# A change to a kernel

A Trainium2 kernel in Tile for eight cores. Each change is traced through the code before it is run; then its result is given, and at the end why.

## The inputs

From the reference program:

~~~python
kernel_name = 'mk_sandwich_d1_jaxref_r8_72153a'
~~~

The reference program's inputs, by name, type and shape, before any split over the cores:

~~~text
L0_attn_x: bfloat16 [2, 2048, 128]
L0_attn_wq: bfloat16 [128, 1024]
L0_attn_wk_down: bfloat16 [128, 64]
L0_attn_wv_down: bfloat16 [128, 64]
L0_attn_wk_up: bfloat16 [32, 128]
L0_attn_wv_up: bfloat16 [32, 128]
L0_attn_wo: bfloat16 [1024, 128]
L0_ffn_w1_w: bfloat16 [512, 128]
L0_ffn_w1_s: bfloat16 [512]
L0_ffn_w2_w: bfloat16 [512, 128]
L0_ffn_w2_s: bfloat16 [512]
L0_ffn_h1_w: bfloat16 [512, 512]
L0_ffn_h1_s: bfloat16 [512]
L0_ffn_h2_w: bfloat16 [512, 512]
L0_ffn_h2_s: bfloat16 [512]
L0_ffn_w3_w: bfloat16 [128, 512]
L0_ffn_w3_s: bfloat16 [128]
~~~

## The kernel

This version passes the check below.

~~~python
import numpy as np
import concourse.bass as bass
import concourse.tile as tile
from concourse import mybir
from concourse.libnrt import PhysicalAddress, get_dma_mask_from_physical, logical_to_physical_core_id
ACT = mybir.ActivationFunctionType
ALU = mybir.AluOpType
F32 = mybir.dt.float32
BF16 = mybir.dt.bfloat16
EPS = 1e-5
SCALE = 128.0 ** -0.5
def _mask(src, dst):
    return 0xFFFF if src == dst else get_dma_mask_from_physical(src, dst)
def _phys(arm, r):
    return logical_to_physical_core_id(arm.logical - arm.logical % 8 + r, arm.node_id_4)
def root_of(arm):
    dst = _phys(arm, 0)
    return PhysicalAddress.from_phys(dst, node_id=arm.node_id_4), _mask(_phys(arm, arm.logical % 8), dst)
def total_inc(arm):
    return sum(_mask(_phys(arm, r), _phys(arm, 0)).bit_count() for r in range(8))
def input_shard_spec():
    return {"L0_attn_x": ("core_a", None, None)}
def kernel(tc, ins, outs):
    nc = tc.nc
    V, S, G, PE = nc.vector, nc.scalar, nc.gpsimd, nc.tensor
    out = outs[0]
    x = ins["L0_attn_x"]
    import contextlib
    st = contextlib.ExitStack()
    with st:
        cp = st.enter_context(tc.sbuf_pool(name="const", bufs=1))
        wk = st.enter_context(tc.sbuf_pool(name="work", bufs=2))
        pp = st.enter_context(tc.sbuf_pool(name="probs", bufs=6))
        ps_stack = contextlib.ExitStack()
        ps_v = st.enter_context(tc.psum_pool(name="ps_v", bufs=1))
        ps_m = st.enter_context(tc.psum_pool(name="ps_m", bufs=3))
        ps_s = ps_stack.enter_context(tc.psum_pool(name="ps_s", bufs=2))
        def const(shape, dt, name):
            return cp.tile(shape, dt, name=name)
        def misc(shape, dt):
            return ps_m.tile(shape, dt, name="misc", tag="misc")
        x_sb = [const([128, 4, 128], BF16, f"x{j}") for j in range(4)]
        xv = x[0].rearrange("(j p c) d -> j p c d", j=4, p=128)
        wq_sb = const([128, 1024], BF16, "wq")
        wkd = const([128, 64], BF16, "wkd")
        wvd = const([128, 64], BF16, "wvd")
        wku = const([32, 128], BF16, "wku")
        wvu = const([32, 128], BF16, "wvu")
        wo_sb = const([128, 8, 128], BF16, "wo")
        nc.scalar.dma_start(out=wq_sb[:], in_=ins["L0_attn_wq"][:, :])
        nc.sync.dma_start(out=x_sb[0][:], in_=xv[0])
        nc.sync.dma_start(out=x_sb[1][:], in_=xv[1])
        nc.scalar.dma_start(out=wku[:], in_=ins["L0_attn_wk_up"][:, :])
        nc.sync.dma_start(out=wkd[:], in_=ins["L0_attn_wk_down"][:, :])
        nc.sync.dma_start(out=wvd[:], in_=ins["L0_attn_wv_down"][:, :])
        wn, sc = {}, {}
        for n in ("w1", "w2", "h1", "h2"):
            sc[n] = const([128, 4], BF16, f"{n}s")
            nc.sync.dma_start(out=sc[n][:], in_=ins[f"L0_ffn_{n}_s"].rearrange("(p t) -> p t", t=4))
        s3 = const([128, 1], BF16, "s3")
        nc.sync.dma_start(out=s3[:], in_=ins["L0_ffn_w3_s"].rearrange("(p t) -> p t", t=1))
        nc.sync.dma_start(out=x_sb[2][:], in_=xv[2])
        nc.sync.dma_start(out=x_sb[3][:], in_=xv[3])
        nc.sync.dma_start(out=wvu[:], in_=ins["L0_attn_wv_up"][:, :])
        nc.sync.dma_start(out=wo_sb[:], in_=ins["L0_attn_wo"].rearrange("(h e) d -> e h d", e=128))
        for n in ("w1", "w2", "h1", "h2"):
            src = ins[f"L0_ffn_{n}_w"]
            wn[n] = const([128, 4, src.shape[1]], BF16, f"{n}n")
            nc.sync.dma_start(out=wn[n][:], in_=src.rearrange("(p t) i -> p t i", t=4))
        w3n = const([128, 512], BF16, "w3n")
        nc.sync.dma_start(out=w3n[:], in_=ins["L0_ffn_w3_w"][:, :])
        order = tc.manual_schedule(engines={mybir.EngineType.PE, mybir.EngineType.Activation,
                                            mybir.EngineType.DVE, mybir.EngineType.Pool})
        order.__enter__()
        cpe = PE.snap(PE.partition_id() % 4, min_val=0, max_val=3)
        heat_ps = ps_v.tile([128, 512], F32, name="pv")
        def heat(k, n=512):
            for _ in range(k):
                PE.matmul(heat_ps[:, 0:n].rearrange("p (a q) -> p a q", q=128), lhsT=ident[:],
                          rhs=ident[:, None, :].to_broadcast([128, n // 128, 128]), start=True, stop=True)
        ident = const([128, 128], BF16, "ident")
        nhalf = const([128, 4], F32, "nhalf")
        epst = const([128, 1], F32, "epst")
        wk4 = const([128, 2, 2, 32], BF16, "wk4")
        wqk = const([128, 4, 2, 2, 32], BF16, "wqk")
        warm = const([128, 2], F32, "warm")
        KT = [const([128, 512], BF16, f"KT{j}") for j in range(4)]
        QT = [const([128, 4, 128], BF16, f"QT{j}") for j in range(4)]
        VL = [const([128, 4, 2, 33], BF16, f"VL{j}") for j in range(4)]
        dg = [[const([128, 2, 4, 128], BF16, f"dg{a}{t}") for t in range(4)] for a in range(2)]
        mask4 = const([128, 4, 32], BF16, "mask4")
        mask = const([128, 32], BF16, "mask")
        gat = const([128, 4, 8, 128], BF16, "gat")
        res = const([128, 4, 128], BF16, "res")
        V.memset(ident[:], 1.0)
        V.memset(epst[:], EPS)
        S.activation(warm[:, 0:1], epst[:], ACT.Sqrt)
        G.affine_select(out=ident[:], in_=ident[:], compare_op=ALU.is_equal, fill=0.0,
                        base=0, pattern=[[-1, 128]], channel_multiplier=1)
        V.memset(mask4[:], 1.0)
        V.memset(nhalf[:], -0.5)
        V.memset(wk4[:], 0.0)
        for t in range(1, 4):
            V.memset(dg[0][t][:, :, :, 0:32 * t], 0.0)
        cidx = V.snap(V.partition_id() % 4, min_val=0, max_val=3)
        def late_consts():
            G.memset(wqk[:].bitcast(F32), 0.0)
            for j in range(4):
                G.memset(VL[j][:, :, :, 32:33], 1.0)
            for cp_ in range(4):
                blk = mask4[32 * cp_:32 * cp_ + 32]
                G.affine_select(out=blk, in_=blk, compare_op=ALU.is_ge, fill=0.0,
                                base=-cp_, pattern=[[1, 4], [4, 32]], channel_multiplier=-4)
        def late_memsets():
            for t in range(1, 4):
                G.memset(dg[1][t][:].bitcast(F32)[:, :, :, 0:16 * t], 0.0)
        def gat_memset(j):
            G.memset(gat[:, j].bitcast(F32), 0.0)
        wkuT = const([128, 32], BF16, "wkuT")
        wqT = const([128, 8, 128], BF16, "wqT")
        def wq_trans(hh):
            t = misc([128, 4, 128], BF16)
            for h in range(4):
                PE.transpose(t[:, h, :], wq_sb[:, (4 * hh + h) * 128:(4 * hh + h + 1) * 128], ident[:])
            S.copy(wqT[:, 4 * hh:4 * hh + 4, :], t[:])
        def wku_trans():
            t = misc([128, 512], BF16)
            PE.transpose(t[:, 0:32], wku[:], ident[0:32, 0:32])
            V.tensor_copy(wkuT[:], t[:, 0:32])
        def wqk_mm():
            t = misc([128, 2, 4, 32], F32)
            for h in range(8):
                PE.matmul(t[:, h // 4, h % 4, :], lhsT=wqT[:, h, :], rhs=wkuT[:], start=True, stop=True)
            S.copy(wqk[:, :, :, 0, :], t[:].rearrange("p g r l -> p r g l"))
        wvuT = const([128, 32], BF16, "wvuT")
        wvo = const([128, 2, 128], BF16, "wvo")
        def prep_wvo():
            t = misc([128, 512], BF16)
            PE.transpose(t[:, 0:32], wvu[:], ident[0:32, 0:32])
            yield
            V.tensor_copy(wvuT[:], t[:, 0:32])
            yield
            t = misc([128, 2, 128], F32)
            for h in range(8):
                g, r = h // 4, h % 4
                PE.matmul(t[32 * r:32 * r + 32, g, :], lhsT=wvuT[:], rhs=wo_sb[:, h, :], start=True, stop=True)
            yield
            m = wk.tile([128, 2], F32, name="wvom")
            V.tensor_reduce(m[:], t[:], axis=mybir.AxisListType.X, op=ALU.add)
            V.tensor_scalar(m[:], m[:], -1.0 / 128, None, op0=ALU.mult)
            for g in range(2):
                V.tensor_scalar(wvo[:, g, :], t[:, g, :], m[:, g:g + 1], None, op0=ALU.add)
            yield
        wT = {n: const([128, 4, 128], BF16, f"{n}T") for n in ("w1", "w2", "w3")}
        for n in ("h1", "h2"):
            wT[n] = const([128, 4, 4, 128], BF16, f"{n}T")
        dgw = {n: const([128, 4, 128], BF16, f"dg_{n}") for n in ("w1", "w2", "h1", "h2")}
        dgw["w3"] = const([128, 128], BF16, "dg_w3")
        cen = const([128, 128], BF16, "cen_w3")
        w2sh = const([128, 4], BF16, "w2sh")
        def diag(n, ts=range(4)):
            if n == "w3":
                G.tensor_tensor(dgw[n][:], ident[:], s3[:].to_broadcast([128, 128]), op=ALU.mult)
                G.memset(cen[:], -1.0 / 128)
                G.tensor_tensor(cen[:], cen[:], s3[:].to_broadcast([128, 128]), op=ALU.mult)
                return
            if n == "w2" and 0 in ts:
                G.tensor_scalar(w2sh[:], sc[n][:], 0.5, None, op0=ALU.mult)
            sv = w2sh if n == "w2" else sc[n]
            for t in ts:
                G.tensor_tensor(dgw[n][:, t, :], ident[:], sv[:, t:t + 1].to_broadcast([128, 128]), op=ALU.mult)
        def prep_ffn(n):
            if n == "w3":
                t = misc([128, 4, 128], F32)
                wv = w3n[:].rearrange("d (p t) -> d t p", t=4)
                for ti in range(4):
                    PE.matmul(t[:, ti, :], lhsT=wv[:, ti, :], rhs=dgw[n][:], start=True, stop=False)
                    PE.matmul(t[:, ti, :], lhsT=wv[:, ti, :], rhs=cen[:], start=False, stop=True)
                yield
                V.tensor_copy(wT[n][:], t[:])
                yield
            elif n in ("w1", "w2"):
                t = misc([128, 4, 128], F32)
                for to in range(4):
                    PE.matmul(t[:, to, :], lhsT=wn[n][:, to, :], rhs=dgw[n][:, to, :], start=True, stop=True)
                yield
                V.tensor_copy(wT[n][:], t[:])
                yield
            else:
                for ti in range(4):
                    t = misc([128, 4, 128], F32)
                    for to in range(4):
                        wv = wn[n][:, to, :].rearrange("o (p t) -> o t p", t=4)
                        PE.matmul(t[:, to, :], lhsT=wv[:, ti, :], rhs=dgw[n][:, to, :], start=True, stop=True)
                    yield
                    V.tensor_copy(wT[n][:, ti], t[:])
                yield
        def rstd_of(var_ap, n, nm):
            r = wk.tile([128, n], F32, name=f"r_{nm}")
            e = wk.tile([128, n], F32, name=f"e_{nm}")
            V.tensor_scalar(e[:], var_ap, EPS, None, op0=ALU.add)
            G.tensor_tensor(r[:], e[:], nhalf[:, 0:n], op=ALU.pow)
            return r
        st0 = [const([128, 4, 6], F32, f"stt{j}") for j in range(4)]
        mv0 = [const([128, 4, 2], F32, f"mv0{j}") for j in range(4)]
        r0 = [const([128, 4], F32, f"r0{j}") for j in range(4)]
        xns = [const([128, 4, 128], BF16, f"xn{j}") for j in range(4)]
        xnTs = [const([128, 4, 4, 32], BF16, f"xnT{j}") for j in range(4)]
        def bn(j, cs):
            for c in cs:
                V.bn_stats(st0[j][:, c, :], x_sb[j][:, c, :])
        def aggr(j):
            for c in range(4):
                V.bn_aggr(mv0[j][:, c, :], st0[j][:, c, :])
        def sqrt_rstd(j):
            S.activation(r0[j][:], mv0[j][:, :, 1], ACT.Sqrt, bias=epst[:, 0:1])
        def norm(j):
            for c in range(4):
                V.tensor_scalar(xns[j][:, c, :], x_sb[j][:, c, :], mv0[j][:, c, 0:1], r0[j][:, c:c + 1],
                                op0=ALU.subtract, op1=ALU.mult)
        def trans(j):
            tp = misc([128, 4, 128], BF16)
            for c in range(4):
                PE.transpose(tp[:, c, :], xns[j][:, c, :], ident[:])
            return tp
        def put_xnT(j, tp):
            V.tensor_copy(xnTs[j][:], tp[:].rearrange("d c (t p) -> d t c p", t=4))
        def kproj(j):
            kp = misc([128, 512], F32)
            PE.matmul(kp[:], lhsT=wk4[:].rearrange("p a b l -> p (a b l)"),
                      rhs=xnTs[j][:].rearrange("d t c p -> d (t c p)"), start=True, stop=True)
            return kp
        def qproj(j, split=False):
            qp = misc([128, 4, 128], F32)
            qb = misc([128, 4, 128], F32) if split else qp
            for r_ in range(4):
                PE.matmul((qp if r_ < 2 else qb)[:, r_, :].rearrange("p (t i) -> p t i", t=4),
                          lhsT=wqk[:, r_].rearrange("p a b l -> p (a b l)"),
                          rhs=xnTs[j][:, :, bass.ds(cpe, 1), :].rearrange("d t o p -> d t (o p)"),
                          start=True, stop=True)
            return qp, qb
        def put_qt(j, qp, qb):
            if qp is not qb:
                S.copy(QT[j][:, 2:4], qb[:, 2:4])
                V.tensor_copy(QT[j][:, 0:2], qp[:, 0:2])
            else:
                V.tensor_copy(QT[j][:], qp[:])
        def vproj(j):
            vp = misc([128, 4, 2, 32], F32)
            for t in range(4):
                PE.matmul(vp[:, t].rearrange("k g l -> k (g l)"), lhsT=xnTs[j][:, t].rearrange("d c p -> d (c p)"),
                          rhs=wvd[:], start=True, stop=True)
            return vp
        def put_vl(j, vp):
            V.tensor_copy(VL[j][:, :, :, 0:32], vp[:])
        def pool_rstd(j):
            e = wk.tile([128, 4], F32, name="e_ln0")
            V.tensor_scalar(e[:], mv0[j][:, :, 1], EPS, None, op0=ALU.add)
            G.tensor_tensor(r0[j][:], e[:], nhalf[:], op=ALU.pow)
        def chunk_stats(j):
            bn(j, range(4))
            yield
            aggr(j)
            pool_rstd(j)
            yield
            yield
            norm(j)
        def chunk_proj(j):
            tp = trans(j)
            yield
            put_xnT(j, tp)
            yield
            qq = qproj(j)
            yield
            put_qt(j, *qq)
            kp = kproj(j)
            yield
            V.tensor_copy(KT[j][:], kp[:])
            vp = vproj(j)
            yield
            put_vl(j, vp)
            yield
        x2s = [const([128, 128], F32, f"x2_{j}") for j in range(4)]
        xfT = [const([128, 128], BF16, f"xfT{j}") for j in range(4)]
        def stats(src, nm):
            s6 = wk.tile([128, 6], F32, name="s6")
            mv = wk.tile([128, 2], F32, name=f"mv{nm}")
            V.bn_stats(s6[:], src)
            V.bn_aggr(mv[:], s6[:])
            return mv, rstd_of(mv[:, 1:2], 1, nm)
        def post(j):
            on = ons[j]
            tp = misc([128, 2, 128], BF16)
            for g in range(2):
                PE.transpose(tp[:, g, :], on[:, 4 * g:4 * g + 4, :].rearrange("q r l -> q (r l)"), ident[:])
            yield
            onT = wk.tile([128, 2, 128], BF16, name="onT")
            V.tensor_copy(onT[:], tp[:])
            yield
            ap_ = misc([128, 128], F32)
            for g in range(2):
                PE.matmul(ap_[:], lhsT=onT[:, g, :], rhs=wvo[:, g, :], start=(g == 0), stop=(g == 1))
            yield
            _, r = stats(ap_[:], "ln1")
            yield
            V.scalar_tensor_tensor(x2s[j][:], ap_[:], r[:, 0:1],
                                   x_sb[j][:, bass.ds(cidx, 1), :].rearrange("p o d -> p (o d)"),
                                   op0=ALU.mult, op1=ALU.add)
            mv, r = stats(x2s[j][:], "ln2")
            yield
            xf = wk.tile([128, 128], BF16, name="xf")
            V.tensor_scalar(xf[:], x2s[j][:], mv[:, 0:1], r[:, 0:1], op0=ALU.subtract, op1=ALU.mult)
            yield
            tp = misc([128, 128], BF16)
            PE.transpose(tp[:], xf[:], ident[:])
            yield
            V.tensor_copy(xfT[j][:], tp[:])
            yield
        hA = [const([128, 4, 128], BF16, f"hA{j}") for j in range(4)]
        def ffn1(j):
            pa = misc([128, 4, 128], F32)
            for t in range(4):
                PE.matmul(pa[:, t, :], lhsT=wT["w1"][:, t, :], rhs=xfT[j][:], start=True, stop=True)
            yield
            pb = misc([128, 4, 128], F32)
            for t in range(4):
                PE.matmul(pb[:, t, :], lhsT=wT["w2"][:, t, :], rhs=xfT[j][:], start=True, stop=True)
            th = wk.tile([128, 4, 128], F32, name="th")
            S.activation(th[:], pa[:], ACT.Tanh, scale=0.5)
            yield
            u = wk.tile([128, 4, 128], F32, name="u")
            V.scalar_tensor_tensor(u[:], th[:], 1.0, pa[:], op0=ALU.add, op1=ALU.mult)
            V.tensor_tensor(hA[j][:], u[:], pb[:], op=ALU.mult)
            yield
        tail_pool = []
        def big():
            return tail_pool[0].tile([128, 4, 128], F32, name="big")
        hG = {}
        def hid_mm(n, j, src, ph):
            for to in range(4):
                for ti in range(4):
                    PE.matmul(ph[:, to, :], lhsT=wT[n][:, ti, to, :], rhs=src[:, ti, :],
                              start=(ti == 0), stop=(ti == 3))
        def hid_gelu(n, j, ph):
            hG[n, j] = wk.tile([128, 4, 128], BF16, name=f"g{n}")
            S.activation(hG[n, j][:], ph[:], ACT.Gelu)
        def out_mm(j):
            pf = misc([128, 128], F32)
            for ti in range(4):
                PE.matmul(pf[:], lhsT=hG["h2", j][:, ti, :], rhs=wT["w3"][:, ti, :], start=(ti == 0), stop=(ti == 3))
            return pf
        def out_stats(pf):
            return stats(pf[:], "ln3")[1]
        def out_res(j, pf, r):
            V.scalar_tensor_tensor(res[:, j, :], pf[:], r[:, 0:1], x2s[j][:], op0=ALU.mult, op1=ALU.add)
        def hid_split(n, src):
            pa, pb = big(), big()
            ph = [pa[:, 0, :], pa[:, 1, :], pb[:, 0, :], pb[:, 1, :]]
            def mm(to, ti):
                PE.matmul(ph[to], lhsT=wT[n][:, ti, to, :], rhs=src[:, ti, :],
                          start=(ti == 0 and to % 2 == 0), stop=(ti == 3), skip_group_check=True)
            for ti in range(2):
                for to in range(4):
                    mm(to, ti)
            for to in range(4):
                for ti in range(2, 4):
                    mm(to, ti)
            g = const([128, 4, 128], BF16, f"last{n}")
            S.activation(g[:, 0:2], pa[:, 0:2], ACT.Gelu)
            S.activation(g[:, 2:4], pb[:, 0:2], ACT.Gelu)
            return g
        steps = []
        for j in range(4):
            dt = [(j, j, t, True) for t in range(4)]
            ot = [(j, k, t, False) for k in range(j) for t in range(4)]
            seq = ot[:4] + [e for p in zip(dt, ot[4:8]) for e in p] + ot[8:] if j > 1 else ot + dt
            steps += [(*e, i == 0, i == len(seq) - 1) for i, e in enumerate(seq)]
        N = len(steps)
        sps, Ps, pvs, ons = {}, {}, {}, {}
        def emit_s(n):
            j, jk, t, diag, first, last = steps[n]
            q0 = 32 * t if diag else 0
            w = 4 * (128 - q0)
            sps[n] = ps_s.tile([128, 2, 512], F32, name="sps")
            for g in range(2):
                PE.matmul(sps[n][:, g, 0:w], lhsT=KT[jk][64 * g:64 * g + 64, t * 128:(t + 1) * 128],
                          rhs=QT[j][64 * g:64 * g + 64, :, q0:128], start=True, stop=True)
        def emit_exp(n):
            j, jk, t, diag, first, last = steps[n]
            q0 = 32 * t if diag else 0
            w = 4 * (128 - q0)
            P = dg[j % 2][t] if diag else pp.tile([128, 2, 4, 128], BF16, name="P")
            Ps[n] = P
            S.activation(P[:, :, :, q0:128], sps[n][:, :, 0:w].rearrange("k g (r q) -> k g r q", r=4),
                         ACT.Exp, scale=SCALE)
            if diag:
                pm = P[:, :, :, q0:q0 + 32].rearrange("k g r q -> k (g r) q")
                G.tensor_tensor(pm, pm, mask[:, None, :].to_broadcast([128, 8, 32]), op=ALU.mult)
        def emit_pv(n):
            j, jk, t, diag, first, last = steps[n]
            if first:
                pvs[j] = ps_v.tile([128, 512], F32, name="pv")
            pvt = pvs[j]
            pv = pvt[:, 0:264].rearrange("p (h e) -> p h e", h=8)
            for h in range(8):
                g, r = h // 4, h % 4
                PE.matmul(pv[:, h, :], lhsT=Ps[n][:, g, r, :], rhs=VL[jk][:, t, g, :],
                          start=(first and h == 0), stop=last, skip_group_check=True)
            PE.matmul(pvt[:, 264:392], lhsT=ident[:], rhs=ident[:], start=False, stop=True, skip_group_check=True)
            if last:
                rc = wk.tile([128, 8], F32, name="rc")
                V.reciprocal(rc[:], pv[:, :, 32])
                on = const([128, 8, 32], BF16, f"on{j}")
                V.tensor_tensor(on[:], pv[:, :, 0:32], rc[:, :, None].to_broadcast([128, 8, 32]), op=ALU.mult)
                ons[j] = on
        def run(g):
            for _ in g:
                pass
        def chain(*gs):
            for g in gs:
                yield from g
        def call(f, *a):
            f(*a)
            yield
        def blanks(k):
            for _ in range(k):
                yield
        def U(f, *a):
            return lambda: f(*a)
        late_consts()
        late_memsets()
        heat(2)
        bn(0, range(4))
        aggr(0)
        sqrt_rstd(0)
        wq_trans(0)
        bn(1, [0])
        V.reciprocal(r0[0][:], r0[0][:])
        V.tensor_copy(wk4[:, :, 0, :], wkd[:].rearrange("p (g l) -> p g l", g=2))
        diag("w1")
        wq_trans(1)
        wku_trans()
        norm(0)
        heat(1, 256)
        wqk_mm()
        S.activation(warm[:, 1:2], epst[:], ACT.Exp)
        bn(1, [1, 2])
        tp = trans(0)
        put_xnT(0, tp)
        heat(1, 256)
        bn(1, [3])
        kp = kproj(0)
        aggr(1)
        V.tensor_copy(KT[0][:, 0:256], kp[:, 0:256])
        qq = qproj(0, True)
        put_qt(0, *qq)
        S.copy(KT[0][:, 256:512], kp[:, 256:512])
        pool_rstd(1)
        emit_s(0)
        emit_s(1)
        vp = vproj(0)
        put_vl(0, vp)
        norm(1)
        V.tensor_copy(mask[:], mask4[:, bass.ds(cidx, 1), :].rearrange("p o q -> p (o q)"))
        heat(1)
        tp = trans(1)
        put_xnT(1, tp)
        heat(1)
        def first_proj():
            qq = qproj(1, True)
            yield
            put_qt(1, *qq)
            kp = kproj(1)
            yield
            V.tensor_copy(KT[1][:], kp[:])
            vp = vproj(1)
            yield
            put_vl(1, vp)
        start = {n: [] for n in range(N)}
        start[0] += [first_proj()]
        start[1] += [chunk_stats(2)]
        start[4] += [prep_wvo(), call(diag, "w2")]
        start[5] += [chunk_proj(2), call(diag, "h1", range(2))]
        start[6] += [call(diag, "h1", range(2, 4))]
        start[8] += [chunk_stats(3)]
        start[9] += [prep_ffn("w1")]
        start[11] += [prep_ffn("w2")]
        start[12] += [chunk_proj(3), call(diag, "h2", range(2))]
        start[13] += [call(diag, "h2", range(2, 4))]
        start[18] += [prep_ffn("h1")]
        start[20] += [call(diag, "w3")]
        start[25] += [prep_ffn("h2")]
        start[31] += [prep_ffn("w3")]
        for j in range(4):
            start[24 + j] += [call(gat_memset, j)]
        pending = []
        active = []
        for n in range(N):
            emit_exp(n)
            if n + 2 < N:
                emit_s(n + 2)
            while pending and n >= pending[0] + (2 if steps[pending[0]][3] or steps[pending[0]][4] else 1):
                m = pending.pop(0)
                emit_pv(m)
                if steps[m][5]:
                    j = steps[m][0]
                    active.insert(0, chain(blanks(1), post(j), ffn1(j)))
            pending.append(n)
            active += start[n]
            active = [g for g in active if next(g, "end") != "end"]
        lat = dict(enumerate(active))
        while lat:
            for j in list(lat):
                if next(lat[j], "end") == "end":
                    del lat[j]
        ph = {}
        for j in range(2):
            ph[j] = misc([128, 4, 128], F32)
            hid_mm("h1", j, hA[j], ph[j])
        for m in pending:
            emit_pv(m)
        ps_stack.close()
        with tc.collective(replica_groups=[list(range(8))], shared_outs=[gat[:]], sems=4) as cc:
            tail_pool.append(st.enter_context(tc.psum_pool(name="ps_t", bufs=4)))
            p3 = post(3)
            hid_gelu("h1", 0, ph[0])
            hid_gelu("h1", 1, ph[1])
            ph[2] = big()
            hid_mm("h1", 2, hA[2], ph[2])
            next(p3)
            hid_gelu("h1", 2, ph[2])
            next(p3)
            next(p3)
            next(p3)
            q = {}
            for j in range(2):
                q[j] = big()
                hid_mm("h2", j, hG["h1", j], q[j])
                hid_gelu("h2", j, q[j])
            pf, r3 = {}, {}
            next(p3)
            pf[0] = out_mm(0)
            next(p3)
            r3[0] = out_stats(pf[0])
            run(p3)
            pa = big()
            for t in range(4):
                PE.matmul(pa[:, t, :], lhsT=wT["w1"][:, t, :], rhs=xfT[3][:], start=True, stop=True)
            pb = big()
            for t in range(4):
                PE.matmul(pb[:, t, :], lhsT=wT["w2"][:, t, :], rhs=xfT[3][:], start=True, stop=True)
            th = wk.tile([128, 4, 128], F32, name="th")
            u = wk.tile([128, 4, 128], F32, name="u")
            for i in range(2):
                hs = slice(2 * i, 2 * i + 2)
                S.activation(th[:, hs], pa[:, hs], ACT.Tanh, scale=0.5)
            for i in range(2):
                hs = slice(2 * i, 2 * i + 2)
                V.scalar_tensor_tensor(u[:, hs], th[:, hs], 1.0, pa[:, hs], op0=ALU.add, op1=ALU.mult)
                V.tensor_tensor(hA[3][:, hs], u[:, hs], pb[:, hs], op=ALU.mult)
            out_res(0, pf[0], r3[0])
            q[2] = big()
            hid_mm("h2", 2, hG["h1", 2], q[2])
            hid_gelu("h2", 2, q[2])
            pf[1] = out_mm(1)
            r3[1] = out_stats(pf[1])
            g1 = hid_split("h1", hA[3])
            pf[2] = out_mm(2)
            out_res(1, pf[1], r3[1])
            r3[2] = out_stats(pf[2])
            hG["h2", 3] = hid_split("h2", g1)
            out_res(2, pf[2], r3[2])
            pf[3] = out_mm(3)
            r3[3] = out_stats(pf[3])
            out_res(3, pf[3], r3[3])
            order.__exit__(None, None, None)
            for j in range(4):
                for arm in tc.SwitchCoreId([mybir.EngineType.Pool]):
                    rank = arm.logical % 8
                    root, emask = root_of(arm)
                    cc.remote_dma(gat[:, j, rank, :], res[:, j, :], remote_sem=cc.sems[j],
                                  pid=root.pnc, routing_id=root.rid, dma_engine_mask=emask)
                    if rank == 0:
                        cc.wait_inc(cc.sems[j], total_inc(arm), acquire=[gat[:, j]])
            for j in range(4):
                nc.sync.dma_start(
                    out=out.rearrange("b (j i c) d -> j i b (c d)", j=4, i=128)[j],
                    in_=gat[:, j].rearrange("i (b c) d -> i b (c d)", b=2))
~~~

## The check

Each version is built for the chip and then run in the instruction-level simulator with its race detector on. The run must end, and the outputs must be finite and agree with the reference within bounds. A version can fail by a data race, a semaphore race, a deadlock, NaN or inf, wrong values, a read of memory that it has not written, or a refusal by the build. The simulator fills memory that was never written with NaN and refuses most reads of bytes that still belong to an earlier tile. Tile gives a tile its slot at its first write; tiles of one tag take their slots in the order in which the code first writes them, while other ready work may be reordered; a deadlock over slots is found when the kernel is built.

## Change 1, to the kernel above

~~~diff
--- before.py
+++ after.py
@@ -9,6 +9,7 @@
 BF16 = mybir.dt.bfloat16
 EPS = 1e-5
 SCALE = 128.0 ** -0.5
+MASKED = -30000.0
 def _mask(src, dst):
     return 0xFFFF if src == dst else get_dma_mask_from_physical(src, dst)
 def _phys(arm, r):
@@ -72,7 +73,6 @@
         order = tc.manual_schedule(engines={mybir.EngineType.PE, mybir.EngineType.Activation,
                                             mybir.EngineType.DVE, mybir.EngineType.Pool})
         order.__enter__()
-        cpe = PE.snap(PE.partition_id() % 4, min_val=0, max_val=3)
         heat_ps = ps_v.tile([128, 512], F32, name="pv")
         def heat(k, n=512):
             for _ in range(k):
@@ -88,8 +88,8 @@
         QT = [const([128, 4, 128], BF16, f"QT{j}") for j in range(4)]
         VL = [const([128, 4, 2, 33], BF16, f"VL{j}") for j in range(4)]
         dg = [[const([128, 2, 4, 128], BF16, f"dg{a}{t}") for t in range(4)] for a in range(2)]
-        mask4 = const([128, 4, 32], BF16, "mask4")
-        mask = const([128, 32], BF16, "mask")
+        mask4 = const([128, 4, 4, 32], BF16, "mask4")
+        mask = const([128, 4, 32], BF16, "mask")
         gat = const([128, 4, 8, 128], BF16, "gat")
         res = const([128, 4, 128], BF16, "res")
         V.memset(ident[:], 1.0)
@@ -97,7 +97,7 @@
         S.activation(warm[:, 0:1], epst[:], ACT.Sqrt)
         G.affine_select(out=ident[:], in_=ident[:], compare_op=ALU.is_equal, fill=0.0,
                         base=0, pattern=[[-1, 128]], channel_multiplier=1)
-        V.memset(mask4[:], 1.0)
+        V.memset(mask4[:], 0.0)
         V.memset(nhalf[:], -0.5)
         V.memset(wk4[:], 0.0)
         for t in range(1, 4):
@@ -109,8 +109,8 @@
                 G.memset(VL[j][:, :, :, 32:33], 1.0)
             for cp_ in range(4):
                 blk = mask4[32 * cp_:32 * cp_ + 32]
-                G.affine_select(out=blk, in_=blk, compare_op=ALU.is_ge, fill=0.0,
-                                base=-cp_, pattern=[[1, 4], [4, 32]], channel_multiplier=-4)
+                G.affine_select(out=blk, in_=blk, compare_op=ALU.is_ge, fill=MASKED,
+                                base=-cp_, pattern=[[1, 4], [0, 4], [4, 32]], channel_multiplier=-4)
         def late_memsets():
             for t in range(1, 4):
                 G.memset(dg[1][t][:].bitcast(F32)[:, :, :, 0:16 * t], 0.0)
@@ -205,6 +205,7 @@
         mv0 = [const([128, 4, 2], F32, f"mv0{j}") for j in range(4)]
         r0 = [const([128, 4], F32, f"r0{j}") for j in range(4)]
         xns = [const([128, 4, 128], BF16, f"xn{j}") for j in range(4)]
+        xqTs = [const([128, 128], BF16, f"xqT{j}") for j in range(4)]
         xnTs = [const([128, 4, 4, 32], BF16, f"xnT{j}") for j in range(4)]
         def bn(j, cs):
             for c in cs:
@@ -224,6 +225,7 @@
                 PE.transpose(tp[:, c, :], xns[j][:, c, :], ident[:])
             return tp
         def put_xnT(j, tp):
+            V.tensor_copy(xqTs[j][:], tp[:, bass.ds(cidx, 1), :].rearrange("p o q -> p (o q)"))
             V.tensor_copy(xnTs[j][:], tp[:].rearrange("d c (t p) -> d t c p", t=4))
         def kproj(j):
             kp = misc([128, 512], F32)
@@ -234,10 +236,8 @@
             qp = misc([128, 4, 128], F32)
             qb = misc([128, 4, 128], F32) if split else qp
             for r_ in range(4):
-                PE.matmul((qp if r_ < 2 else qb)[:, r_, :].rearrange("p (t i) -> p t i", t=4),
-                          lhsT=wqk[:, r_].rearrange("p a b l -> p (a b l)"),
-                          rhs=xnTs[j][:, :, bass.ds(cpe, 1), :].rearrange("d t o p -> d t (o p)"),
-                          start=True, stop=True)
+                PE.matmul((qp if r_ < 2 else qb)[:, r_, :], lhsT=wqk[:, r_].rearrange("p a b l -> p (a b l)"),
+                          rhs=xqTs[j][:], start=True, stop=True)
             return qp, qb
         def put_qt(j, qp, qb):
             if qp is not qb:
@@ -326,6 +326,7 @@
             for t in range(4):
                 PE.matmul(pb[:, t, :], lhsT=wT["w2"][:, t, :], rhs=xfT[j][:], start=True, stop=True)
             th = wk.tile([128, 4, 128], F32, name="th")
+            yield
             S.activation(th[:], pa[:], ACT.Tanh, scale=0.5)
             yield
             u = wk.tile([128, 4, 128], F32, name="u")
@@ -382,9 +383,14 @@
             q0 = 32 * t if diag else 0
             w = 4 * (128 - q0)
             sps[n] = ps_s.tile([128, 2, 512], F32, name="sps")
+            if diag:
+                for g in range(2):
+                    PE.matmul(sps[n][:, g, 0:w].rearrange("k (r q) -> k r q", r=4)[:, :, 0:32], lhsT=ident[:],
+                              rhs=mask[:], start=True, stop=False, skip_group_check=True)
             for g in range(2):
                 PE.matmul(sps[n][:, g, 0:w], lhsT=KT[jk][64 * g:64 * g + 64, t * 128:(t + 1) * 128],
-                          rhs=QT[j][64 * g:64 * g + 64, :, q0:128], start=True, stop=True)
+                          rhs=QT[j][64 * g:64 * g + 64, :, q0:128], start=not diag, stop=True,
+                          skip_group_check=diag)
         def emit_exp(n):
             j, jk, t, diag, first, last = steps[n]
             q0 = 32 * t if diag else 0
@@ -393,9 +399,6 @@
             Ps[n] = P
             S.activation(P[:, :, :, q0:128], sps[n][:, :, 0:w].rearrange("k g (r q) -> k g r q", r=4),
                          ACT.Exp, scale=SCALE)
-            if diag:
-                pm = P[:, :, :, q0:q0 + 32].rearrange("k g r q -> k (g r) q")
-                G.tensor_tensor(pm, pm, mask[:, None, :].to_broadcast([128, 8, 32]), op=ALU.mult)
         def emit_pv(n):
             j, jk, t, diag, first, last = steps[n]
             if first:
@@ -406,7 +409,8 @@
                 g, r = h // 4, h % 4
                 PE.matmul(pv[:, h, :], lhsT=Ps[n][:, g, r, :], rhs=VL[jk][:, t, g, :],
                           start=(first and h == 0), stop=last, skip_group_check=True)
-            PE.matmul(pvt[:, 264:392], lhsT=ident[:], rhs=ident[:], start=False, stop=True, skip_group_check=True)
+            if not diag:
+                PE.matmul(pvt[:, 264:392], lhsT=ident[:], rhs=ident[:], start=False, stop=True, skip_group_check=True)
             if last:
                 rc = wk.tile([128, 8], F32, name="rc")
                 V.reciprocal(rc[:], pv[:, :, 32])
@@ -429,7 +433,7 @@
             return lambda: f(*a)
         late_consts()
         late_memsets()
-        heat(2)
+        heat(6)
         bn(0, range(4))
         aggr(0)
         sqrt_rstd(0)
@@ -444,25 +448,27 @@
         heat(1, 256)
         wqk_mm()
         S.activation(warm[:, 1:2], epst[:], ACT.Exp)
-        bn(1, [1, 2])
+        bn(1, [1])
         tp = trans(0)
         put_xnT(0, tp)
         heat(1, 256)
+        bn(1, [2])
+        qq = qproj(0, True)
+        kp = kproj(0)
+        put_qt(0, *qq)
         bn(1, [3])
-        kp = kproj(0)
+        V.tensor_copy(KT[0][:, 0:256], kp[:, 0:256])
+        S.copy(KT[0][:, 256:512], kp[:, 256:512])
+        V.tensor_copy(mask[:], mask4[:, bass.ds(cidx, 1)].rearrange("p o r q -> p (o r) q"))
+        heat(1, 256)
         aggr(1)
-        V.tensor_copy(KT[0][:, 0:256], kp[:, 0:256])
-        qq = qproj(0, True)
-        put_qt(0, *qq)
-        S.copy(KT[0][:, 256:512], kp[:, 256:512])
         pool_rstd(1)
         emit_s(0)
         emit_s(1)
         vp = vproj(0)
         put_vl(0, vp)
         norm(1)
-        V.tensor_copy(mask[:], mask4[:, bass.ds(cidx, 1), :].rearrange("p o q -> p (o q)"))
-        heat(1)
+        heat(3)
         tp = trans(1)
         put_xnT(1, tp)
         heat(1)
@@ -479,7 +485,7 @@
         start = {n: [] for n in range(N)}
         start[0] += [first_proj()]
         start[1] += [chunk_stats(2)]
-        start[4] += [prep_wvo(), call(diag, "w2")]
+        start[2] += [prep_wvo(), call(diag, "w2")]
         start[5] += [chunk_proj(2), call(diag, "h1", range(2))]
         start[6] += [call(diag, "h1", range(2, 4))]
         start[8] += [chunk_stats(3)]
@@ -499,7 +505,7 @@
             emit_exp(n)
             if n + 2 < N:
                 emit_s(n + 2)
-            while pending and n >= pending[0] + (2 if steps[pending[0]][3] or steps[pending[0]][4] else 1):
+            while pending and n >= pending[0] + (2 if steps[pending[0]][4] else 1):
                 m = pending.pop(0)
                 emit_pv(m)
                 if steps[m][5]:
~~~

### Trace

1. Hunks in order.
   - `MASKED = -30000.0` is added and `cpe` is removed.
   - `mask4` becomes [128,4,4,32] and `mask` becomes [128,4,32]. The memset is 0.0, the fill is MASKED, and the pattern gains `[0, 4]`.
   - `xqTs` is new, 4 × [128,128] BF16, written in `put_xnT` from PSUM `tp`. `qproj` reads it.
   - `ffn1` gains a `yield` before Tanh, which affects tag "misc" (3 slots).
   - `emit_s` gains two mask matmuls on diagonal steps, and the score matmuls there use `start=not diag`.
   - The Pool multiply in `emit_exp` goes. The filler matmul in `emit_pv` runs only off the diagonal.
   - Warm-up is reordered: `heat` counts change, `qproj(0)` now precedes `kproj(0)`, and `mask` is copied earlier.
   - `prep_wvo` and diag w2 start at step 2. The PV lag becomes 2 for first steps only.

2. Mask values. For block `cp_`, the affine value is `-cp_ + c + 4q - 4p`. It is kept at 0 where it is ≥ 0 and becomes MASKED otherwise. Key token 4p+cp_ against query token 4q+c is the old causal test, repeated over r by step 0. `mask4[:, ds(cidx,1)]` has o stride 128 and r stride 32, so `(o r)` folds to 4 rows of 32. A masked score becomes about -30000·0.088 = -2650, whose exp is 0. A kept score gains exactly 0. The values hold.

3. PSUM accumulation in `emit_s`. `sps[n]` is [128,2,512] F32, so g selects one 2 KiB bank. The mask matmul with `start=True` writes 4×32 columns: the first 32 of each r-run of 128-q0. At t=0 the run is 128 wide (w=512). At t=3 the run is 32 and w=128, so the mask covers everything. Does `start=False` then give right scores in columns the mask did not touch? The Trainium skill's PSUM page says `first_mm` clears the bits of the whole bank in the quadrants written, and a later matmul without it adds where the bit is set and overwrites where it is clear. All 128 partitions are written, so masked columns add and the rest overwrite. It closes on `start=not diag`.

4. Row tiles. The mask matmul contracts 128 rows and the score matmul 64 rows at 64·g. Could they collide in a bank? The collision that page names is between different row tiles of one tiling mode. Here the full-height matmul shares rows with either half. The two halves go to separate banks by `sps[n][:, g, 0:w]`, and the tensor-engine page says matmuls start and complete in program order. No unordered pair is seen.

5. Query path. Before, the columns were `xnTs[:, t, cpe, p]` in (t,p) order. Now `xqTs` is `tp[:, cidx, :]`, whose 128 columns are (t p) already, and `cidx` has the same formula as `cpe`. VectorE reads one bf16 PSUM operand, which is legal. `put_xnT(j)` precedes every `qproj(j)`: calls for 0 and 1, and successive yields in `chunk_proj` for 2 and 3. No use of `cpe` remains.

6. First reads of `mask`. `V.tensor_copy(mask[:], ...)` now stands before `emit_s(0)`. It waits for Pool's `late_consts`, which needs only VectorE memsets issued earlier. No cycle, and no unwritten read.

7. Removed Pool multiply and filler. P is now written only by the exp. Its zero columns below q0 still come from the `dg` memsets. Columns 264:392 of pv are never read. Steps 0, 4, 12 and 24 are first, and h=0 still carries `start`.

8. Lag and generators. Steps are j0: 0–3, j1: 4–11, j2: 12–23, j3: 24–39. PV(3) now falls at n=4, so chain0 blanks at 4, transposes at 5 and reads `wvo` at 7. `prep_wvo` runs 2,3,4,5 and writes `wvo` at 5. `ffn1(0)` reads w1 at 13 (written at 10) and w2 at 14 (written at 12). PV(11) falls at 12. At n=39 only step 39 is left pending, and the existing loop after it emits it.

9. "misc" slots, setup and early trips. In setup, qp, qb and kp are three live, and `put_qt` and the KT copies release them before `vproj(0)`. n=2: vp plus the wvu transpose, two. n=5: the wvo tile, the chain0 transpose and the chunk 2 transpose peak at three only if the first is not yet read, and `prep_wvo` stands ahead of `chunk_proj(2)`. n=7 to 12: at most two.

10. The crowded trips.
    - n=13: chunk 3 tp, chain1 tp and pa are three; `put_xnT` then frees one.
    - n=14: the onT copy frees chain1 tp, then pb and qp bring pa, pb, qp to three. The added `yield` leaves Tanh for 15 and the `u` ops for 16.
    - n=15: chain1 is at the front of `active`, so `ap_` is written as a fourth tile before any release in text order.

    Does that deadlock? qp's reader, VectorE `put_qt(3)`, is emitted at 15 and depends only on the earlier `qproj`. No VectorE instruction waiting on `ap_` stands before it. So a slot frees and `ap_` takes it.

11. Next, kp at n=15 needs a slot while pa, pb and `ap_` are live. VectorE at n=16 runs `bn_stats(ap_)`, satisfied by the earlier matmul, then `u` and `hA[0]`, then the KT copy. `u` needs Tanh, which sits on ScalarE behind exp(15) only, whose scores were issued at n=13. So `u` and `hA` free pa and pb, kp proceeds, and the KT copy follows. No cycle.

12. The argument uses any freed slot. Were `ap_` tied strictly to pa's slot, `bn_stats(ap_)` would stand before `u` on VectorE and a cycle would form. The slot is assigned at first write, so the freed qp slot is the one available; this remains the residual risk. The old timing also had four at n=16 (pa, pb, kp, `ap_`), with the releasing `u` later in text, so text-order overshoot alone does not block.

13. Later trips. n=19: two. n=22: pa, t, pb are three, then the h1 copy releases t. Chain1's Tanh is at 23 and `u` at 24. Chain2 starts at 24 and uses at most two with h2. pa, pb at 33 and 34, Tanh 35, `u` 36. All finish before the loop ends, so `ph[0]` and `ph[1]` find free slots.

14. The score tiles still have two slots: `emit_s(n+2)` follows `emit_exp(n)`. SBUF grows by about 2 KiB per partition, which is small.

15. Weighing. Mask arithmetic, PSUM bits and write-before-read all close. The riskiest new access is `ap_` at n=15, closed by `V.tensor_copy(QT[j][:], qp[:])` freeing a slot before VectorE needs `ap_`. The forecast is a pass, with a slot deadlock as the main alternative.

Verdict before the run: it passes the check (chance of passing: 77 in 100).

### Result

The version passed the check.

## Why change 1 passed

A near version read memory that it had not written, or went out of bounds:

~~~text
concourse.bass_interp.WorkerFailure: Worker process crashed during simulation: 1 (exit code 1), 2 (exit code 1), 3 (exit code 1), 4 (exit code 1), 5 (exit code 1), 6 (exit code 1), 7 (exit code 1), 8 (exit code 1)
Worker 1 raised RuntimeError: Attempt to read data for sbuf tensor wvo_200 (id: 59) accessed memory that's uninitialized
(The other workers' errors are in this exception's `raised`, and on stderr.)
~~~

From that version to this one:

~~~diff
--- before.py
+++ after.py
@@ -486,5 +486,5 @@
         start[0] += [first_proj()]
         start[1] += [chunk_stats(2)]
-        start[4] += [prep_wvo(), call(diag, "w2")]
+        start[2] += [prep_wvo(), call(diag, "w2")]
         start[5] += [chunk_proj(2), call(diag, "h1", range(2))]
         start[6] += [call(diag, "h1", range(2, 4))]
~~~

The easiest break is the order between `prep_wvo` and `post(0)`. The new lag test, `2 if steps[pending[0]][4] else 1`, moves `emit_pv(3)` from n=5 to n=4, because step 3 is diagonal but not first. The inserted chain then blanks at 4, transposes at 5, copies `onT` at 6 and runs the matmul with `rhs=wvo[:, g, :]` at 7.

`prep_wvo` writes `wvo` on its fourth resumption. With `start[2] += [prep_wvo(), call(diag, "w2")]` that is n=5, two trips before the read.

The near version kept `start[4]`, so the write fell at n=7 too. `active.insert(0, ...)` runs the chain ahead of `prep_wvo` in that trip, so the read was emitted before any write. Its message names exactly this: `wvo_200`, "uninitialized". The two versions differ in that one line.

The earlier kernel also had `start[4]`. It was protected by the lag of 2 for diagonal steps: `post(0)` read `wvo` at n=8, after the write at 7. The deciding rule, from the check as the message shows it, is that memory must be written before it is read; the trip numbers come from the code.

The trace in hindsight. Step 8 decided it: `wvo` is read at 7 and written at 5, exactly the margin whose loss the near run shows. Step 15 ranked the `ap_` slot at n=15 as the riskiest place, whereas the near version failed on `wvo`, which step 8 had already closed. The pass settles step 12's open doubt for the build and simulator: a fourth "misc" tile at n=15 makes no slot deadlock. That step rested on the freed `qp` slot being the one given to `ap_`; no run shows which slot was taken. On step 4's row-tile question the pass shows only that the simulator reported nothing; no chip run is given.

To carry over. When a change shortens the lag that starts a generator placed at the front of `active`, count the trip of each producer's write and each consumer's first read again, including which runs first within a shared trip.
